# A change to a kernel

A Trainium2 kernel in Tile. Each change is traced through the code before it is run; then its result is given, and at the end why.

## The inputs

The reference program's inputs, by name, type and shape:

~~~text
x: float32 [16, 256, 32, 32]
L0_conv_w_proj: float32 [256, 768]
L0_conv_b_proj: float32 [768]
L0_conv_w_out: float32 [256, 256]
L0_conv_b_out: float32 [256]
L1_conv_gn1_w: float32 [256]
L1_conv_gn1_b: float32 [256]
L1_conv_gn2_w: float32 [256]
L1_conv_gn2_b: float32 [256]
L1_conv_qkv_w: float32 [768, 256]
L1_conv_proj_w: float32 [256, 256]
L1_conv_proj_b: float32 [256]
L1_conv_phys_bias: float32 [1, 8, 1, 1]
L1_conv_mlp_w1: float32 [1024, 256]
L1_conv_mlp_b1: float32 [1024]
L1_conv_mlp_w2: float32 [256, 1024]
L1_conv_mlp_b2: float32 [256]
~~~

## The kernel

This version passes the check below.

~~~python
from contextlib import ExitStack
import concourse.bass as bass
import concourse.tile as tile
from concourse import mybir
from concourse.masks import make_identity
from concourse._compat import with_exitstack
F32 = mybir.dt.float32
I32 = mybir.dt.int32
AF = mybir.ActivationFunctionType
ALU = mybir.AluOpType
AX = mybir.AxisListType
P = 128
GROUPS = 32
EPS = 1e-5
HEADS0, D0 = 4, 64
HEADS1, D1 = 8, 32
TB = 512
HALF = P // 2
DEN_MAX = 1e25
DEN_MIN = 1e-20
class Later:
    def __init__(self):
        self.queue = []
    def after(self, steps, fn):
        self.queue.append([steps, fn])
    def tick(self):
        due = []
        for q in self.queue:
            q[0] -= 1
        due = [q for q in self.queue if q[0] <= 0]
        self.queue = [q for q in self.queue if q[0] > 0]
        for _, fn in due:
            fn()
    def flush(self):
        while self.queue:
            self.tick()
@with_exitstack
def kernel_body(
    ctx: ExitStack,
    tc: tile.TileContext,
    x: bass.AP,
    w_proj: bass.AP,
    b_proj: bass.AP,
    w_out: bass.AP,
    b_out: bass.AP,
    gn1_w: bass.AP,
    gn1_b: bass.AP,
    gn2_w: bass.AP,
    gn2_b: bass.AP,
    qkv_wT: bass.AP,
    proj_wT: bass.AP,
    proj_b: bass.AP,
    phys_bias: bass.AP,
    mlp_w1T: bass.AP,
    mlp_b1: bass.AP,
    mlp_w2T: bass.AP,
    mlp_b2: bass.AP,
    out: bass.AP,
):
    nc = tc.nc
    B, C, S = x.shape
    HID = mlp_w1T.shape[1]
    CC = C // P
    SB = S // P
    NT = S // TB
    HC = HID // P
    GSZ = C // GROUPS
    const = ctx.enter_context(tc.tile_pool(name="const", bufs=1))
    wp = const.tile([P, CC, 3, HEADS0, D0], F32, name="wp")
    for t in (1, 0, 2):
        for cc in range(CC):
            (nc.gpsimd if cc else nc.scalar).dma_start(
                wp[:, cc, t],
                w_proj[cc * P : (cc + 1) * P, :].rearrange(
                    "p (h t d) -> p t h d", t=3, d=D0
                )[:, t],
            )
    bp = b_proj.rearrange("(g i t d) -> i t d g", i=2, t=3, d=D0)
    bqk = const.tile([P, 3, HEADS0 // 2], F32, name="bqk")
    for i in range(2):
        for t in range(3):
            nc.gpsimd.dma_start(bqk[i * D0 : (i + 1) * D0, t, :], bp[i, t])
    pb = const.tile([P, HEADS1], F32, name="pb")
    nc.gpsimd.dma_start(pb, phys_bias.partition_broadcast(P))
    def load_vec(v, n, name):
        t = const.tile([P, n], F32, name=name)
        nc.gpsimd.dma_start(t, v.rearrange("(c p) -> p c", p=P))
        return t
    bo = load_vec(b_out, CC, "bo")
    g1w = load_vec(gn1_w, CC, "g1w")
    g1b = load_vec(gn1_b, CC, "g1b")
    g2w = load_vec(gn2_w, CC, "g2w")
    g2b = load_vec(gn2_b, CC, "g2b")
    pjb = load_vec(proj_b, CC, "pjb")
    m1b = load_vec(mlp_b1, HC, "m1b")
    m2b = load_vec(mlp_b2, CC, "m2b")
    def load_mat(w, name):
        k, n = w.shape
        t = const.tile([P, k // P, n], F32, name=name)
        nc.scalar.dma_start(t, w.rearrange("(c p) n -> p c n", p=P))
        return t
    wo = load_mat(w_out, "wo")
    wq = load_mat(qkv_wT, "wq")
    wpj = load_mat(proj_wT, "wpj")
    w1 = load_mat(mlp_w1T, "w1")
    w2 = load_mat(mlp_w2T, "w2")
    ident = const.tile([P, P], F32, name="ident")
    make_identity(nc, ident)
    gind = const.tile([P, P // GSZ], F32, name="gind")
    nc.vector.tensor_reduce(
        gind, ident.rearrange("p (g j) -> p g j", j=GSZ), AX.X, ALU.add
    )
    gavg = const.tile([P, P // GSZ, GSZ], F32, name="gavg")
    nc.vector.tensor_scalar(
        gavg,
        gind.unsqueeze(2).to_broadcast([P, P // GSZ, GSZ]),
        1.0 / GSZ,
        None,
        ALU.mult,
    )
    gavg = gavg.rearrange("p g j -> p (g j)")
    mhalf = const.tile([P, CC], F32, name="mhalf")
    nc.gpsimd.memset(mhalf, -0.5)
    ones = const.tile([P, D0], F32, name="ones")
    nc.gpsimd.memset(ones, 1.0)
    ebias = const.tile([P, HEADS1], F32, name="ebias")
    nc.scalar.activation(ebias, pb, AF.Exp)
    eones = const.tile([P, HEADS1, D1], F32, name="eones")
    nc.vector.tensor_copy(eones, ebias.unsqueeze(2).to_broadcast([P, HEADS1, D1]))
    bvo = const.tile([P, CC], F32, name="bvo")
    in_range = const.tile([P, 1], I32, name="in_range")
    with ExitStack() as first:
        first_pass(
            first, tc, x, out,
            dict(
                wp=wp, bqk=bqk, pb=pb, bo=bo, g1w=g1w, g1b=g1b, g2w=g2w,
                g2b=g2b, pjb=pjb, m1b=m1b, m2b=m2b, wo=wo, wq=wq, wpj=wpj, w1=w1,
                w2=w2, ident=ident, gavg=gavg, mhalf=mhalf, ones=ones, eones=eones,
                bvo=bvo,
                in_range=in_range,
            ),
        )
    good = nc.values_load(in_range[0:1, 0:1], min_val=0, max_val=1)
    with tc.If(good == 0):
        with ExitStack() as again:
            general_pass(
                again, tc, x, out,
                dict(
                    wp=wp, bqk=bqk, pb=pb, bo=bo, g1w=g1w, g1b=g1b, g2w=g2w,
                    g2b=g2b, pjb=pjb, m1b=m1b, m2b=m2b, wo=wo, wq=wq, wpj=wpj, w1=w1,
                    w2=w2, ident=ident, gavg=gavg, mhalf=mhalf, b_proj=b_proj,
                ),
            )
def first_pass(ctx, tc, x, out, k):
    nc = tc.nc
    B, C, S = x.shape
    CC, SB, NT = C // P, S // P, S // TB
    HC = k["w1"].shape[2] // P
    later = Later()
    act = ctx.enter_context(tc.tile_pool(name="act", bufs=1))
    work = ctx.enter_context(tc.tile_pool(name="work", bufs=2))
    small = ctx.enter_context(tc.tile_pool(name="small", bufs=2))
    ps_s = ctx.enter_context(
        tc.tile_pool(name="ps_s", bufs=1, space=bass.MemoryType.PSUM)
    )
    ps_a = ctx.enter_context(
        tc.tile_pool(name="ps_a", bufs=2, space=bass.MemoryType.PSUM)
    )
    turn, kept = [0], set()
    dram = ctx.enter_context(
        tc.tile_pool(name="dram", bufs=4, space=bass.MemoryType.DRAM)
    )
    def wide(name, n=None):
        while n is None:
            if turn[0] not in kept:
                n = turn[0]
            turn[0] = (turn[0] + 1) % 3
        return ps_s.tile([P, 2, TB], F32, tag=f"s{n}", name=name)
    def bank(name):
        return ps_a.tile([P, TB], F32, tag="acc", name=name)
    dsum, isum = (act.tile([P, 4 * TB // P], F32, name=n) for n in ("dsum", "isum"))
    for tot in (dsum, isum):
        nc.gpsimd.memset(tot, 0.0)
    def load_x(b):
        t = act.tile([P, CC, S], F32, tag="x", name=f"x_{b}", bufs=3)
        for cc in range(CC):
            nc.sync.dma_start(t[:, cc, :], x[b, cc * P : (cc + 1) * P, :])
        return t
    cols = [P]
    def product(o, w, r, **flags):
        for c0 in range(0, P, cols[0]):
            sl = slice(c0, c0 + cols[0])
            nc.tensor.matmul(o[sl], w[:, sl], r, **flags)
    def denominators(key, d, n, waits, then):
        w = 4 * TB // P
        spread = work.tile([P, w], F32, tag="spread", name=f"sp_{key}", bufs=2)
        row = dram.tile([4 * TB // n, n], F32, tag="row", name=f"row_{key}", bufs=4)
        full = work.tile([P, CC * TB], F32, tag="full", name=f"rd_{key}", bufs=1)[:, :n]
        nc.sync.dma_start(spread, d[::32].rearrange("p (a b) -> p a b", b=w))
        def invert():
            inverse = work.tile([P, w], F32, tag="inverse", name=f"inv_{key}", bufs=2)
            nc.vector.reciprocal(inverse, spread)
            nc.sync.dma_start(row.rearrange("r (a b) -> (r a) b", b=w), inverse)
            nc.gpsimd.tensor_add(dsum, dsum, spread)
            nc.gpsimd.tensor_add(isum, isum, inverse)
            num = P * n // (4 * TB)
            for r in range(P // num):
                nc.sync.dma_start(
                    full[r * num : (r + 1) * num], row[r].partition_broadcast(num)
                )
            later.after(waits[1], lambda: then(full))
        later.after(waits[0], invert)
    def den_copy(key, den):
        d = work.tile([P, TB], F32, tag="d", name=f"d_{key}", bufs=1)
        nc.scalar.copy(d, den)
        return d
    def attention_a(b, qT, kT, v, project):
        key, D, lag = f"a_{b}", D0, 2
        items = [(t, c) for t in range(NT) for c in range(CC)]
        units = [(i, kb) for i in range(len(items)) for kb in range(SB)]
        res = act.tile([P, CC, S], F32, tag="res", name=f"res_{key}")
        accs, held, sums = {}, {}, {}
        def scores(i, kb):
            t, c = items[i]
            s = wide(f"s_{key}_{i}_{kb}")
            for g in range(2):
                for h in range(0, P, HALF):
                    nc.tensor.matmul(
                        s[h : h + HALF, g, :],
                        kT[g * D : (g + 1) * D, c, kb * P + h : kb * P + h + HALF],
                        qT[g * D : (g + 1) * D, c, t * TB : (t + 1) * TB],
                        start=True,
                        stop=True,
                    )
            e = work.tile([P, 2, TB], F32, tag="e", name=f"e_{key}_{i}_{kb}", bufs=8)
            nc.scalar.activation(e, s, AF.Exp, scale=float(D) ** -0.5)
            return i, kb, e
        def weigh(i, kb, e):
            t, c = items[i]
            if kb == 0:
                if i % 2:
                    kept.add(2)
                    acc = wide(f"acc_{key}_{i}", 2)
                    accs[i] = [acc[:, h, :] for h in range(2)]
                else:
                    accs[i] = [bank(f"acc_{key}_{i}_{h}") for h in range(2)]
            for h in range(2):
                for g in range(2):
                    nc.tensor.matmul(
                        accs[i][h][g * D : (g + 1) * D, :],
                        v[h * HALF : (h + 1) * HALF, kb, c * 2 + g],
                        e[h * HALF : (h + 1) * HALF, g, :],
                        start=(kb == 0),
                        stop=(kb == SB - 1),
                    )
            if kb == 0:
                held[i] = e
                return
            if kb == 1:
                sums[i] = work.tile([P, 2, TB], F32, tag="es", name=f"es_{key}_{i}", bufs=4)
            nc.vector.tensor_add(sums[i], held[i] if kb == 1 else sums[i], e)
            if kb == SB - 1:
                r = res[:, c, t * TB : (t + 1) * TB]
                one, two = accs.pop(i)
                nc.scalar.copy(r, one)
                nc.vector.tensor_add(r, r, two)
                kept.discard(2)
                if c == CC - 1:
                    later.after(1, lambda: normalise(t))
        def normalise(t):
            half = TB // 2
            den = wide(f"den_{key}_{t}")[:, 0, :]
            for c in range(CC):
                for g in range(2):
                    for h in range(2):
                        j = (2 * g + h) * 32
                        nc.tensor.matmul(
                            den[j : j + 32, c * half : (c + 1) * half],
                            k["ones"][:, :32],
                            sums[t * CC + c][:, g, h * half : (h + 1) * half],
                            start=True,
                            stop=True,
                        )
            denominators(
                f"{key}_{t}", den_copy(f"{key}_{t}", den), CC * TB,
                (2, 5) if t < NT - 1 else (1, 1),
                lambda full: scale(t, full),
            )
        def scale(t, full):
            r = res[:, :, t * TB : (t + 1) * TB]
            halves = [
                y.rearrange(form, c=CC, h=2)
                for y, form in ((r, "p c (h q) -> p c h q"), (full, "p (h c q) -> p c h q"))
            ]
            nc.vector.tensor_mul(halves[0], *halves)
            later.after(1 if t < NT - 1 else 4, lambda: project(t, res))
        cols[0] = 32
        pending = []
        for n, u in enumerate(units):
            pending.append(scores(*u))
            if n >= lag:
                weigh(*pending.pop(0))
            yield
        for p in pending:
            weigh(*p)
            if p is pending[-1]:
                cols[0] = P
            yield
    def attention_b(b, qT, kT, v, project):
        key, D = f"b_{b}", D1
        G = P // D
        items = [(t, c) for c in range(CC) for t in range(NT)]
        units = [(i, kb) for i in range(len(items)) for kb in range(SB)]
        res = {}
        accs, held, sums = {}, {}, {}
        def scores(i, kb):
            t, c = items[i]
            tiles = [wide(f"s_{key}_{i}_{kb}_{n}") for n in range(G // 2)]
            for g in range(G):
                for h in range(0, P, HALF):
                    nc.tensor.matmul(
                        tiles[g // 2][h : h + HALF, g % 2, :],
                        kT[g * D : (g + 1) * D, c, kb * P + h : kb * P + h + HALF],
                        qT[g * D : (g + 1) * D, c, t * TB : (t + 1) * TB],
                        start=True,
                        stop=True,
                    )
            es = []
            for n, s in enumerate(tiles):
                e = work.tile(
                    [P, 2, TB], F32, tag="e", name=f"e_{key}_{i}_{kb}_{n}", bufs=8
                )
                nc.scalar.activation(e, s, AF.Exp, scale=float(D) ** -0.5)
                es.append(e)
            return i, kb, es
        def weigh(i, kb, es):
            t, c = items[i]
            if kb == 0:
                accs[i] = bank(f"acc_{key}_{i}")
            for g in range(G):
                nc.tensor.matmul(
                    accs[i][g * D : (g + 1) * D, :],
                    v[:, kb, c * G + g],
                    es[g // 2][:, g % 2, :],
                    start=(kb == 0),
                    stop=(kb == SB - 1),
                )
            if kb == 0:
                held[i] = es
                return
            if kb == 1:
                sums[i] = [
                    work.tile([P, 2, TB], F32, tag="es", name=f"es_{key}_{i}_{n}", bufs=4)
                    for n in range(G // 2)
                ]
            for n, e in enumerate(es):
                d = sums[i][n]
                nc.vector.tensor_add(d, held[i][n] if kb == 1 else d, e)
            if kb == SB - 1:
                if t not in res:
                    res[t] = act.tile(
                        [P, CC, TB], F32, tag="res1" if t else "res", name=f"res_{key}_{t}"
                    )
                r = res[t][:, c, :]
                nc.scalar.copy(r, accs.pop(i))
                last = i == len(items) - 1
                later.after(1 if last else 2, lambda: normalise(i, r, last))
        def normalise(i, r, last):
            t, c = items[i]
            den = bank(f"den_{key}_{i}")
            for g in range(G):
                nc.tensor.matmul(
                    den[g * D : (g + 1) * D, :],
                    k["eones"][:, c * G + g],
                    sums[i][g // 2][:, g % 2, :],
                    start=True,
                    stop=True,
                )
            denominators(
                f"{key}_{i}", den_copy(f"{key}_{i}", den), TB,
                ((3, 5) if b + 1 < B else (1, 1)) if last else (2, 2),
                lambda full: scale(i, r, last, full),
            )
        def scale(i, r, last, full):
            t, c = items[i]
            nc.vector.tensor_mul(r, r, full)
            if c == CC - 1:
                wait = (10 if b + 1 < B else 1) if last else 1
                later.after(wait, lambda: project(t, res[t]))
        cols[0] = D
        pending = None
        for u in units:
            now = scores(*u)
            if pending:
                weigh(*pending)
            pending = now
            yield
        weigh(*pending)
        yield
        cols[0] = P
    def out_proj(key, w, nk, src, bias, xs, t, stats):
        ps = wide(f"{key}_{t}")
        for co in range(CC):
            for kc in range(nk):
                product(
                    ps[:, co, :],
                    w[:, kc, co * P : (co + 1) * P],
                    src(kc),
                    start=(kc == 0),
                    stop=(kc == nk - 1),
                )
        for co in range(CC):
            y = xs[:, co, t * TB : (t + 1) * TB]
            nc.vector.scalar_tensor_tensor(
                y, ps[:, co, :], bias[:, co : co + 1], y, ALU.add, ALU.add
            )
            if stats is not None:
                nc.vector.bn_stats(stats[:, co, t, :], y)
    def group_norm(key, src, stats, gw, gb, tag, out_tile, wait):
        st = {}
        def averages(name, src):
            ps = wide(name)
            if cols[0] == P:
                product(ps[:, 0, :CC], k["gavg"], src, start=True, stop=True)
                return [(slice(0, P), ps[:, 0, :CC])]
            halves = [slice(h, h + HALF) for h in range(0, P, HALF)]
            for n, sl in enumerate(halves):
                nc.tensor.matmul(
                    ps[sl, n, :CC], k["gavg"][sl, sl], src[sl], start=True, stop=True
                )
            return [(sl, ps[sl, n, :CC]) for n, sl in enumerate(halves)]
        def means():
            mv = small.tile([P, CC, 2], F32, tag="mv", name=f"mv_{key}")
            for cc in range(CC):
                nc.vector.bn_aggr(mv[:, cc, :], stats[:, cc].rearrange("p t k -> p (t k)"))
            mean_c = small.tile([P, CC], F32, tag="mean_c", name=f"mean_c_{key}")
            nc.vector.tensor_copy(mean_c, mv[:, :, 0])
            st.update(mv=mv, mean_c=mean_c)
            later.after(wait, variances)
        def variances():
            mean = small.tile([P, CC], F32, tag="mean", name=f"mean_{key}")
            for sl, ps in averages(f"gm_{key}", st["mean_c"]):
                nc.vector.tensor_copy(mean[sl], ps)
            dv = small.tile([P, CC], F32, tag="dv", name=f"dv_{key}")
            nc.vector.tensor_sub(dv, st["mean_c"], mean)
            nc.vector.tensor_mul(dv, dv, dv)
            tv = small.tile([P, CC], F32, tag="tv", name=f"tv_{key}")
            nc.vector.tensor_add(tv, dv, st["mv"][:, :, 1])
            st.update(mean=mean, tv=tv)
            later.after(1 if cols[0] == P else 2, apply)
        def apply():
            rstd = small.tile([P, CC], F32, tag="rstd", name=f"rstd_{key}")
            for sl, ps in averages(f"gv_{key}", st["tv"]):
                nc.vector.tensor_scalar(rstd[sl], ps, EPS, None, ALU.add)
            nc.gpsimd.tensor_tensor(rstd, rstd, k["mhalf"], ALU.pow)
            a = small.tile([P, CC], F32, tag="ga", name=f"ga_{key}")
            nc.vector.tensor_mul(a, rstd, gw)
            ma = small.tile([P, CC], F32, tag="gma", name=f"gma_{key}")
            nc.vector.tensor_mul(ma, st["mean"], a)
            c = small.tile([P, CC], F32, tag="gc", name=f"gc_{key}")
            nc.vector.tensor_sub(c, gb, ma)
            y = act.tile([P, CC, S], F32, tag=tag, name=f"gn_{key}")
            out_tile.append(y)
            for t in range(NT):
                sl = slice(t * TB, (t + 1) * TB)
                for cc in range(CC):
                    nc.vector.tensor_scalar(
                        y[:, cc, sl], src[:, cc, sl],
                        a[:, cc : cc + 1], c[:, cc : cc + 1], ALU.mult, ALU.add,
                    )
        means()
    def qkv(key, D, src, weights, b_qk, v_scale, qT, kT, v_dst):
        def qk(ch, which, t):
            ps = wide(f"qk_{key}_{ch}_{which}_{t}")[:, 0]
            for cc in range(CC):
                product(
                    ps,
                    weights(cc, which)[:, ch * P : (ch + 1) * P],
                    src[:, cc, t * TB : (t + 1) * TB],
                    start=(cc == 0),
                    stop=(cc == CC - 1),
                )
            d = (kT if which else qT)[:, ch, t * TB : (t + 1) * TB]
            if b_qk is None:
                nc.scalar.copy(d, ps)
            else:
                nc.scalar.activation(
                    d, ps, AF.Identity, bias=b_qk[:, which, ch : ch + 1]
                )
        def v(n):
            ps = wide(f"v_{key}_{n}")[:, 0]
            for i in range(2):
                sb = 2 * n + i
                for cc in range(CC):
                    product(
                        ps[:, i * C : (i + 1) * C],
                        src[:, cc, sb * P : (sb + 1) * P],
                        weights(cc, 2),
                        start=(cc == 0),
                        stop=(cc == CC - 1),
                    )
            d = v_dst[:, 2 * n : 2 * n + 2]
            ps = ps.rearrange("p (b h d) -> p b h d", b=2, d=D)
            if v_scale is None:
                nc.scalar.copy(d, ps)
            else:
                nc.vector.tensor_mul(
                    d, ps, v_scale.unsqueeze(1).to_broadcast([P, 2, C // D, D])
                )
        return (
            [
                lambda ch=ch, which=which, t=t: qk(ch, which, t)
                for ch in range(CC) for which in (1, 0) for t in range(NT)
            ],
            [lambda n=n: v(n) for n in range(SB // 2)],
        )
    def qkv_0(b, xb):
        q = act.tile([P, CC, S], F32, tag="q0", name=f"q0_{b}")
        kk = act.tile([P, CC, S], F32, tag="k0", name=f"k0_{b}")
        v = act.tile([P, SB, HEADS0, D0], F32, tag="v0", name=f"v0_{b}")
        return (q, kk, v), qkv(
            f"a{b}", D0, xb,
            lambda cc, which: k["wp"][:, cc, which].rearrange("p h d -> p (h d)"),
            k["bqk"], None, q, kk, v,
        )
    def qkv_1(b, xn):
        q = act.tile([P, CC, S], F32, tag="q1", name=f"q1_{b}")
        kk = act.tile([P, CC, S], F32, tag="k1", name=f"k1_{b}")
        v = act.tile([P, SB, HEADS1, D1], F32, tag="v1", name=f"v1_{b}")
        return (q, kk, v), qkv(
            f"b{b}", D1, xn,
            lambda cc, which: k["wq"][:, cc, which * C : (which + 1) * C],
            None, k["eones"], q, kk, v,
        )
    def attention_0(b, qkv_tiles, xb, norm):
        q, kk, v = qkv_tiles
        stats = small.tile([P, CC, NT, 6], F32, tag="st0", name=f"st0_{b}", bufs=2)
        def project(t, res):
            out_proj(
                f"o{b}", k["wo"], CC,
                lambda kc: res[:, kc, t * TB : (t + 1) * TB],
                k["bvo"], xb, t, stats,
            )
            if t == NT - 1:
                norm(stats)
        return attention_a(b, q, kk, v, project)
    def attention_1(b, qkv_tiles, xb, norm):
        q, kk, v = qkv_tiles
        stats = small.tile([P, CC, NT, 6], F32, tag="st1", name=f"st1_{b}", bufs=2)
        def project(t, res):
            out_proj(
                f"j{b}", k["wpj"], CC,
                lambda kc: res[:, kc, :],
                k["pjb"], xb, t, stats,
            )
            if t == NT - 1:
                norm(stats)
        return attention_b(b, q, kk, v, project)
    def mlp(b, xb, hn):
        gs = {}
        def hidden(t, hc):
            ps = wide(f"m1_{b}_{t}_{hc}")[:, 0, :]
            for cc in range(CC):
                nc.tensor.matmul(
                    ps,
                    k["w1"][:, cc, hc * P : (hc + 1) * P],
                    hn[0][:, cc, t * TB : (t + 1) * TB],
                    start=(cc == 0),
                    stop=(cc == CC - 1),
                )
            g = work.tile([P, TB], F32, tag="g", name=f"g_{b}_{t}_{hc}", bufs=16)
            nc.scalar.activation(g, ps, AF.Gelu, bias=k["m1b"][:, hc : hc + 1])
            gs[t, hc] = g
        def reduce(t, co, half):
            n = TB // 2
            ps = wide(f"m2_{b}_{t}_{co}_{half}")[:, 0, :n]
            for hc in range(HC):
                product(
                    ps,
                    k["w2"][:, hc, co * P : (co + 1) * P],
                    gs[t, hc][:, half * n : (half + 1) * n],
                    start=(hc == 0),
                    stop=(hc == HC - 1),
                )
            y = xb[:, co, t * TB + half * n : t * TB + (half + 1) * n]
            nc.vector.scalar_tensor_tensor(
                y, ps, k["m2b"][:, co : co + 1], y, ALU.add, ALU.add
            )
            if half:
                nc.sync.dma_start(
                    out[b, co * P : (co + 1) * P, t * TB : (t + 1) * TB],
                    xb[:, co, t * TB : (t + 1) * TB],
                )
        return (
            [lambda t=t, hc=hc: hidden(t, hc) for t in range(NT) for hc in range(HC)],
            [
                lambda t=t, co=co, half=half: reduce(t, co, half)
                for t in range(NT) for co in range(CC) for half in range(2)
            ],
        )
    def run(stage, fill=None):
        for n, _ in enumerate(stage):
            later.tick()
            if fill and n in fill:
                fill[n]()
    def run_pieces(pieces):
        for piece in pieces:
            piece()
            later.tick()
    xs = {0: load_x(0)}
    tiles0, (first_qk, first_v) = qkv_0(0, xs[0])
    run_pieces(first_qk + first_v)
    def fold_bias():
        ps = wide("bvo")[:, 0, :]
        for co in range(CC):
            for kc in range(CC):
                nc.tensor.matmul(
                    ps[:, co : co + 1],
                    k["wo"][:, kc, co * P : (co + 1) * P],
                    k["bqk"][:, 2, kc : kc + 1],
                    start=(kc == 0),
                    stop=(kc == CC - 1),
                )
        nc.vector.tensor_add(k["bvo"], ps[:, :CC], k["bo"])
    later.after(2, fold_bias)
    hidden, outputs = [], []
    last = NT * CC * SB - 1
    for b in range(B):
        if b + 1 < B:
            xs[b + 1] = load_x(b + 1)
        xn = []
        run(
            attention_0(
                b, tiles0, xs[b],
                lambda st, b=b, xn=xn: group_norm(
                    f"g{b}", xs[b], st, k["g1w"], k["g1b"], "res", xn, 3
                ),
            )
        )
        first = []
        if b + 1 < B:
            tiles0, (first_qk, first_v) = qkv_0(b + 1, xs[b + 1])
            first = first_qk + first_v
        run_pieces(first if b == 0 else hidden)
        later.flush()
        tiles1, (qk, v) = qkv_1(b, xn[0])
        n = len(qk) // CC
        run_pieces(qk[:n] + v)
        fill = dict(zip((0, 1, 2, 4), qk[n:]))
        rest = outputs + (first if b > 0 else [])
        end = []
        if b == B - 1:
            rest, end = rest[:4], rest[4:]
        for m, piece in enumerate(rest):
            fill[5 + m * (last - 5) // (len(rest) - 1)] = piece
        hn = []
        run(
            attention_1(
                b, tiles1, xs[b],
                lambda st, b=b, hn=hn: group_norm(
                    f"h{b}", xs[b], st, k["g2w"], k["g2b"], "q1", hn,
                    4 if b + 1 < B else 2,
                ),
            ),
            fill,
        )
        run_pieces(end)
        hidden, outputs = mlp(b, xs[b], hn)
    later.flush()
    run_pieces(hidden + outputs)
    ok = small.tile([P, 2], F32, name="ok", bufs=1)
    for j, (what, most) in enumerate(((dsum, DEN_MAX), (isum, 1.0 / DEN_MIN))):
        top = small.tile([P, 1], F32, tag="top", name=f"top_{j}")
        nc.vector.tensor_reduce(top, what, AX.X, ALU.add)
        nc.vector.tensor_scalar(ok[:, j : j + 1], top, most, None, ALU.is_le)
    both = small.tile([P, 1], F32, name="both", bufs=1)
    nc.vector.tensor_mul(both, ok[:, 0:1], ok[:, 1:2])
    row = bank("ok_row")
    nc.tensor.transpose(row[0:1, :P], both, k["ident"])
    least = small.tile([P, 1], F32, name="least", bufs=1)
    nc.vector.tensor_reduce(least[0:1], row[0:1, :P], AX.X, ALU.min)
    nc.vector.tensor_copy(k["in_range"][0:1], least[0:1])
def general_pass(ctx, tc, x, out, k):
    nc = tc.nc
    B, C, S = x.shape
    CC, SB, NT, QT = C // P, S // P, S // TB, TB // P
    HC = k["w1"].shape[2] // P
    act = ctx.enter_context(tc.tile_pool(name="g_act", bufs=1))
    work = ctx.enter_context(tc.tile_pool(name="g_work", bufs=2))
    small = ctx.enter_context(tc.tile_pool(name="g_small", bufs=2))
    ps_s = ctx.enter_context(
        tc.tile_pool(name="g_ps_s", bufs=2, space=bass.MemoryType.PSUM)
    )
    ps_m = ctx.enter_context(
        tc.tile_pool(name="g_ps_m", bufs=4, space=bass.MemoryType.PSUM)
    )
    bv = small.tile([P, HEADS0, D0], F32, name="bv", bufs=1)
    nc.gpsimd.dma_start(
        bv,
        k["b_proj"].rearrange("(h t d) -> t h d", t=3, d=D0)[2].partition_broadcast(P),
    )
    pbs = small.tile([P, HEADS1], F32, name="pbs", bufs=1)
    nc.vector.tensor_scalar(pbs, k["pb"], float(D1) ** 0.5, None, ALU.mult)
    def mm_tile(name):
        return ps_m.tile([P, TB], F32, tag="mm", name=name)
    def attention(key, H, D, qA, kA, vA, scale, bias, resT):
        nb = H // qA.shape[1]
        per = P // D
        for t in range(NT):
            tb = slice(t * TB, (t + 1) * TB)
            for h in range(H):
                lo, sl = (h % nb) * 64, h // nb
                nm = small.tile([P, QT], F32, tag="nm", name=f"nm_{key}_{t}_{h}")
                for j in range(QT):
                    qb = t * QT + j
                    s = ps_s.tile([P, NT, TB], F32, tag="s", name=f"m_{key}_{t}_{h}_{j}")
                    for u in range(NT):
                        nc.tensor.matmul(
                            s[:, u, :],
                            qA[lo : lo + D, sl, qb * P : (qb + 1) * P],
                            kA[lo : lo + D, sl, u * TB : (u + 1) * TB],
                            start=True,
                            stop=True,
                        )
                    nc.vector.tensor_reduce(
                        nm[:, j : j + 1], s, AX.XY, ALU.max, negate=True
                    )
                row = mm_tile(f"row_{key}_{t}_{h}")
                for j in range(QT):
                    nc.tensor.transpose(
                        row[0:1, j * P : (j + 1) * P], nm[:, j : j + 1], k["ident"]
                    )
                d = qA[lo + D : lo + D + 1, sl, tb]
                if bias is None:
                    nc.vector.tensor_copy(d, row[0:1, :])
                else:
                    nc.vector.tensor_scalar(
                        d, row[0:1, :], pbs[0:1, h : h + 1], None, ALU.subtract
                    )
                acc = mm_tile(f"acc_{key}_{t}_{h}")
                for kb in range(SB):
                    s = ps_s.tile([P, NT, TB], F32, tag="s", name=f"w_{key}_{t}_{h}_{kb}")
                    nc.tensor.matmul(
                        s[:, 0, :],
                        kA[lo : lo + D + 1, sl, kb * P : (kb + 1) * P],
                        qA[lo : lo + D + 1, sl, tb],
                        start=True,
                        stop=True,
                    )
                    e = work.tile([P, TB], F32, tag="e", name=f"e_{key}_{t}_{h}_{kb}")
                    nc.scalar.activation(
                        e, s[:, 0, :], AF.Exp, scale=scale,
                        bias=0.0 if bias is None else bias[:, h : h + 1],
                    )
                    nc.tensor.matmul(
                        acc[: 2 * D, :],
                        vA[:, kb, h].rearrange("p o d -> p (o d)"),
                        e,
                        start=(kb == 0),
                        stop=(kb == SB - 1),
                    )
                rden = work.tile([P, TB], F32, tag="rden", name=f"rden_{key}_{t}_{h}")
                nc.vector.reciprocal(rden[:D, :], acc[D : 2 * D, :])
                r0 = (h % per) * D
                nc.vector.tensor_mul(
                    resT[r0 : r0 + D, h // per, tb], acc[:D, :], rden[:D, :]
                )
    def out_proj(key, w, nk, src, bias, xs, t, stats):
        for co in range(CC):
            ps = mm_tile(f"{key}_{t}_{co}")
            for kc in range(nk):
                nc.tensor.matmul(
                    ps,
                    w[:, kc, co * P : (co + 1) * P],
                    src(kc),
                    start=(kc == 0),
                    stop=(kc == nk - 1),
                )
            y = xs[:, co, t * TB : (t + 1) * TB]
            nc.vector.scalar_tensor_tensor(
                y, ps, bias[:, co : co + 1], y, ALU.add, ALU.add
            )
            if stats is not None:
                nc.vector.bn_stats(stats[:, co, t, :], y)
    def group_norm(key, src, stats, gw, gb):
        def tiny(name):
            return small.tile([P, CC], F32, tag=name, name=f"{name}_{key}")
        mv = small.tile([P, CC, 2], F32, tag="mv", name=f"mv_{key}")
        for cc in range(CC):
            nc.vector.bn_aggr(mv[:, cc, :], stats[:, cc].rearrange("p t k -> p (t k)"))
        mean_c, mean, dv, sq, tv = (tiny(n) for n in ("mean_c", "mean", "dv", "sq", "tv"))
        ve, rstd, a, ma, c = (tiny(n) for n in ("ve", "rstd", "a", "ma", "c"))
        nc.vector.tensor_copy(mean_c, mv[:, :, 0])
        ps = mm_tile(f"gm_{key}")
        nc.tensor.matmul(ps[:, :CC], k["gavg"], mean_c, start=True, stop=True)
        nc.vector.tensor_copy(mean, ps[:, :CC])
        nc.vector.tensor_sub(dv, mean_c, mean)
        nc.vector.tensor_mul(sq, dv, dv)
        nc.vector.tensor_add(tv, sq, mv[:, :, 1])
        ps2 = mm_tile(f"gv_{key}")
        nc.tensor.matmul(ps2[:, :CC], k["gavg"], tv, start=True, stop=True)
        nc.vector.tensor_scalar(ve, ps2[:, :CC], EPS, None, ALU.add)
        nc.gpsimd.tensor_tensor(rstd, ve, k["mhalf"], ALU.pow)
        nc.vector.tensor_mul(a, rstd, gw)
        nc.vector.tensor_mul(ma, mean, a)
        nc.vector.tensor_sub(c, gb, ma)
        y = act.tile([P, CC, S], F32, tag="gn", name=f"gn_{key}")
        for cc in range(CC):
            nc.vector.tensor_scalar(
                y[:, cc, :], src[:, cc, :],
                a[:, cc : cc + 1], c[:, cc : cc + 1], ALU.mult, ALU.add,
            )
        return y
    def qkv(key, H, D, src, weights, b_qk, b_v):
        nb, per = (1, 2) if D == 64 else (2, 4)
        qA = act.tile([P, H // nb, S], F32, tag="qA", name=f"qA_{key}")
        kA = act.tile([P, H // nb, S], F32, tag="kA", name=f"kA_{key}")
        vA = act.tile([P, SB, H, 2, D], F32, tag="vA", name=f"vA_{key}")
        for i in range(nb):
            nc.gpsimd.memset(kA[i * 64 + D : i * 64 + D + 1], 1.0)
        nc.gpsimd.memset(vA[:, :, :, 1, :], 1.0)
        for ch in range(CC):
            for which, dst in ((0, qA), (1, kA)):
                for t in range(NT):
                    ps = mm_tile(f"qk_{key}_{ch}_{which}_{t}")
                    for cc in range(CC):
                        nc.tensor.matmul(
                            ps,
                            weights(cc, which)[:, ch * P : (ch + 1) * P],
                            src[:, cc, t * TB : (t + 1) * TB],
                            start=(cc == 0),
                            stop=(cc == CC - 1),
                        )
                    for i in range(per):
                        h = ch * per + i
                        lo = (h % nb) * 64
                        d = dst[lo : lo + D, h // nb, t * TB : (t + 1) * TB]
                        p = ps[i * D : (i + 1) * D, :]
                        if b_qk is None:
                            nc.vector.tensor_copy(d, p)
                        else:
                            bias = b_qk[i * D : (i + 1) * D, which, ch : ch + 1]
                            nc.vector.tensor_scalar(d, p, bias, None, ALU.add)
        for sb in range(SB):
            ps = mm_tile(f"v_{key}_{sb}")
            for cc in range(CC):
                nc.tensor.matmul(
                    ps[:, :C],
                    src[:, cc, sb * P : (sb + 1) * P],
                    weights(cc, 2),
                    start=(cc == 0),
                    stop=(cc == CC - 1),
                )
            psv = ps[:, :C].rearrange("p (h d) -> p h d", d=D)
            if b_v is None:
                nc.vector.tensor_copy(vA[:, sb, :, 0, :], psv)
            else:
                nc.vector.tensor_tensor(vA[:, sb, :, 0, :], psv, b_v, ALU.add)
        return qA, kA, vA
    with tc.For_i(0, B, 1) as b:
        xb = act.tile([P, CC, S], F32, tag="x", name="gx")
        nc.sync.dma_start(
            xb, x[bass.ds(b, 1)].rearrange("o (c p) s -> p (o c) s", p=P)
        )
        res = act.tile([P, CC, S], F32, tag="res", name="gres")
        st = small.tile([P, CC, NT, 6], F32, tag="st", name="gst0")
        attention(
            "ga", HEADS0, D0,
            *qkv(
                "ga", HEADS0, D0, xb,
                lambda cc, which: k["wp"][:, cc, which].rearrange("p h d -> p (h d)"),
                k["bqk"], bv,
            ),
            float(D0) ** -0.5, None, res,
        )
        for t in range(NT):
            out_proj(
                "go", k["wo"], CC, lambda kc: res[:, kc, t * TB : (t + 1) * TB],
                k["bo"], xb, t, st,
            )
        xn = group_norm("gg", xb, st, k["g1w"], k["g1b"])
        res1 = act.tile([P, CC, S], F32, tag="res", name="gres1")
        st1 = small.tile([P, CC, NT, 6], F32, tag="st", name="gst1")
        attention(
            "gb", HEADS1, D1,
            *qkv(
                "gb", HEADS1, D1, xn,
                lambda cc, which: k["wq"][:, cc, which * C : (which + 1) * C],
                None, None,
            ),
            float(D1) ** -0.5, k["pb"], res1,
        )
        for t in range(NT):
            out_proj(
                "gj", k["wpj"], CC, lambda kc: res1[:, kc, t * TB : (t + 1) * TB],
                k["pjb"], xb, t, st1,
            )
        hn = group_norm("gh", xb, st1, k["g2w"], k["g2b"])
        for t in range(NT):
            g = act.tile([P, HC, TB], F32, tag="g", name=f"gg_{t}")
            for hc in range(HC):
                ps = mm_tile(f"gm1_{t}_{hc}")
                for cc in range(CC):
                    nc.tensor.matmul(
                        ps,
                        k["w1"][:, cc, hc * P : (hc + 1) * P],
                        hn[:, cc, t * TB : (t + 1) * TB],
                        start=(cc == 0),
                        stop=(cc == CC - 1),
                    )
                nc.scalar.activation(
                    g[:, hc, :], ps, AF.Gelu, bias=k["m1b"][:, hc : hc + 1]
                )
            out_proj("gm2", k["w2"], HC, lambda kc: g[:, kc, :], k["m2b"], xb, t, None)
        nc.sync.dma_start(
            out[bass.ds(b, 1)].rearrange("o (c p) s -> p (o c) s", p=P), xb
        )
def kernel(**inputs):
    import numpy as _np
    import concourse.bacc as _bacc
    import concourse.tile as _tile
    from concourse import mybir as _mybir
    from concourse.bass_utils import run_bass_kernel_spmd as _run
    x = _np.asarray(inputs["x"])
    B, C, H, W = x.shape
    given = {"x": x.reshape(B, C, H * W)}
    for name in (
        "L0_conv_w_proj", "L0_conv_b_proj", "L0_conv_w_out", "L0_conv_b_out",
        "L1_conv_gn1_w", "L1_conv_gn1_b", "L1_conv_gn2_w", "L1_conv_gn2_b",
        "L1_conv_qkv_w", "L1_conv_proj_w", "L1_conv_proj_b", "L1_conv_phys_bias",
        "L1_conv_mlp_w1", "L1_conv_mlp_b1", "L1_conv_mlp_w2", "L1_conv_mlp_b2",
    ):
        a = _np.asarray(inputs[name])
        if name in ("L1_conv_qkv_w", "L1_conv_proj_w", "L1_conv_mlp_w1", "L1_conv_mlp_w2"):
            a = a.T
        elif name == "L1_conv_phys_bias":
            a = a.reshape(-1)
        given[name] = a
    nc = _bacc.Bacc("TRN2", target_bir_lowering=False, num_devices=1)
    arrays, args = {}, []
    for name, a in given.items():
        a = _np.ascontiguousarray(a)
        arrays[f"in_{name}_dram"] = a
        args.append(nc.dram_tensor(f"in_{name}_dram", a.shape, _mybir.dt.from_np(a.dtype), kind="ExternalInput").ap())
    args.append(nc.dram_tensor("out_0_dram", (B, C, H * W), F32, kind="ExternalOutput").ap())
    with _tile.TileContext(nc) as tc:
        kernel_body(tc, *args)
    r = _run(nc, [arrays], core_ids=[0])
    return r.results[0]["out_0_dram"].reshape(B, C, H, W)
~~~

## The check

Each version is built for the chip and then run in the instruction-level simulator with its race detector on. The run must end, and the outputs must be finite and agree with the reference within bounds. A version can fail by a data race, a semaphore race, a deadlock, NaN or inf, wrong values, a read of memory that it has not written, or a refusal by the build. The simulator fills memory that was never written with NaN and refuses most reads of bytes that still belong to an earlier tile. Tile gives a tile its slot at its first write; tiles of one tag take their slots in the order in which the code first writes them, while other ready work may be reordered; a deadlock over slots is found when the kernel is built.

## Change 1, to the kernel above

~~~diff
--- before.py
+++ after.py
@@ -166,15 +166,17 @@
     ps_a = ctx.enter_context(
         tc.tile_pool(name="ps_a", bufs=2, space=bass.MemoryType.PSUM)
     )
-    turn, kept = [0], set()
     dram = ctx.enter_context(
         tc.tile_pool(name="dram", bufs=4, space=bass.MemoryType.DRAM)
     )
+    order, kept = [0, 1, 2], set()
+    def use(n):
+        order.remove(n)
+        order.append(n)
     def wide(name, n=None):
-        while n is None:
-            if turn[0] not in kept:
-                n = turn[0]
-            turn[0] = (turn[0] + 1) % 3
+        if n is None:
+            n = next(m for m in order if m not in kept)
+        use(n)
         return ps_s.tile([P, 2, TB], F32, tag=f"s{n}", name=name)
     def bank(name):
         return ps_a.tile([P, TB], F32, tag="acc", name=name)
@@ -222,6 +224,8 @@
         accs, held, sums = {}, {}, {}
         def scores(i, kb):
             t, c = items[i]
+            if kb == 0 and i % 2:
+                kept.add(2)
             s = wide(f"s_{key}_{i}_{kb}")
             for g in range(2):
                 for h in range(0, P, HALF):
@@ -239,7 +243,6 @@
             t, c = items[i]
             if kb == 0:
                 if i % 2:
-                    kept.add(2)
                     acc = wide(f"acc_{key}_{i}", 2)
                     accs[i] = [acc[:, h, :] for h in range(2)]
                 else:
@@ -264,7 +267,8 @@
                 one, two = accs.pop(i)
                 nc.scalar.copy(r, one)
                 nc.vector.tensor_add(r, r, two)
-                kept.discard(2)
+                if i % 2:
+                    kept.discard(2)
                 if c == CC - 1:
                     later.after(1, lambda: normalise(t))
         def normalise(t):
@@ -283,7 +287,7 @@
                         )
             denominators(
                 f"{key}_{t}", den_copy(f"{key}_{t}", den), CC * TB,
-                (2, 5) if t < NT - 1 else (1, 1),
+                (2, 7) if t < NT - 1 else (1, 1),
                 lambda full: scale(t, full),
             )
         def scale(t, full):
@@ -298,12 +302,14 @@
         pending = []
         for n, u in enumerate(units):
             pending.append(scores(*u))
+            if n == len(units) - 1:
+                break
             if n >= lag:
                 weigh(*pending.pop(0))
             yield
-        for p in pending:
-            weigh(*p)
-            if p is pending[-1]:
+        while pending:
+            weigh(*pending.pop(0))
+            if not pending:
                 cols[0] = P
             yield
     def attention_b(b, qT, kT, v, project):
@@ -557,7 +563,7 @@
                 norm(stats)
         return attention_b(b, q, kk, v, project)
     def mlp(b, xb, hn):
-        gs = {}
+        gs, held, slot = {}, [], []
         def hidden(t, hc):
             ps = wide(f"m1_{b}_{t}_{hc}")[:, 0, :]
             for cc in range(CC):
@@ -571,10 +577,17 @@
             g = work.tile([P, TB], F32, tag="g", name=f"g_{b}_{t}_{hc}", bufs=16)
             nc.scalar.activation(g, ps, AF.Gelu, bias=k["m1b"][:, hc : hc + 1])
             gs[t, hc] = g
-        def reduce(t, co, half):
+        def reduce(t, co, half, part):
             n = TB // 2
-            ps = wide(f"m2_{b}_{t}_{co}_{half}")[:, 0, :n]
-            for hc in range(HC):
+            if part == 0:
+                held.append(wide(f"m2_{b}_{t}_{co}_{half}")[:, 0, :n])
+                kept.add(order[-1])
+                slot.append(order[-1])
+            else:
+                use(slot[-1])
+                kept.discard(slot.pop())
+            ps = held[-1]
+            for hc in range(part * HC // 2, (part + 1) * HC // 2):
                 product(
                     ps,
                     k["w2"][:, hc, co * P : (co + 1) * P],
@@ -582,6 +595,8 @@
                     start=(hc == 0),
                     stop=(hc == HC - 1),
                 )
+            if part == 0:
+                return
             y = xb[:, co, t * TB + half * n : t * TB + (half + 1) * n]
             nc.vector.scalar_tensor_tensor(
                 y, ps, k["m2b"][:, co : co + 1], y, ALU.add, ALU.add
@@ -594,19 +609,24 @@
         return (
             [lambda t=t, hc=hc: hidden(t, hc) for t in range(NT) for hc in range(HC)],
             [
-                lambda t=t, co=co, half=half: reduce(t, co, half)
+                lambda t=t, co=co, half=half, part=part: reduce(t, co, half, part)
                 for t in range(NT) for co in range(CC) for half in range(2)
+                for part in range(2)
             ],
         )
     def run(stage, fill=None):
         for n, _ in enumerate(stage):
+            pieces = fill.get(n, ()) if fill else ()
+            if n > last:
+                run_pieces(pieces, False)
             later.tick()
-            if fill and n in fill:
-                fill[n]()
-    def run_pieces(pieces):
+            if n <= last:
+                run_pieces(pieces, False)
+    def run_pieces(pieces, tick=True):
         for piece in pieces:
             piece()
-            later.tick()
+            if tick:
+                later.tick()
     xs = {0: load_x(0)}
     tiles0, (first_qk, first_v) = qkv_0(0, xs[0])
     run_pieces(first_qk + first_v)
@@ -645,14 +665,16 @@
         later.flush()
         tiles1, (qk, v) = qkv_1(b, xn[0])
         n = len(qk) // CC
-        run_pieces(qk[:n] + v)
-        fill = dict(zip((0, 1, 2, 4), qk[n:]))
+        run_pieces(qk[:n] + v[:1])
+        own = [v[1], qk[n], v[2], qk[n + 1], v[3], *qk[n + 2 :]]
+        fill = {m: [piece] for m, piece in enumerate(own)}
         rest = outputs + (first if b > 0 else [])
         end = []
         if b == B - 1:
-            rest, end = rest[:4], rest[4:]
+            rest, end = rest[:8], rest[8:]
         for m, piece in enumerate(rest):
-            fill[5 + m * (last - 5) // (len(rest) - 1)] = piece
+            at = len(own) + m * (last + 1 - len(own)) // max(1, len(rest) - 1)
+            fill.setdefault(at, []).append(piece)
         hn = []
         run(
             attention_1(
~~~

### Trace

1. Hunks in order.
 - `wide`: the rotating `turn` becomes `order`, a least-recently-used list over tags s0, s1, s2 (two PSUM banks each), with `kept` excluded.
 - `attention_a.scores`: `kept.add(2)` moves here from `weigh`; the discard becomes conditional on odd `i`.
 - `normalise`: waits (2, 5) become (2, 7) for the first t.
 - Tail of `attention_a`: `break` plus `while pending`.
 - `mlp.reduce`: each reduction is split into parts 0 and 1, holding its PSUM tile between them (`held`, `slot`, `kept`).
 - `run` and `run_pieces`: lists of pieces per step, and a different order past `last`.
 - Batch loop: v pieces 1 to 3 and the second half of qk move into the fill; `rest` is cut at 8.

2. Sizes. `ps[:, i * C : (i + 1) * C]` with two blocks in a 512-column bank, and a four-entry zip over the second half of qk, fit C=256, CC=2, NT=2, S=1024, SB=8. The 16 buffers of tag g fit NT*HC=16, so HC=8. `last` = 31. PSUM stays at 3*2+2 = 8 banks, with no new tag.

3. `wide` by hand. Start `[0,1,2]`: picks 0, order `[1,2,0]`; then 1, 2, 0. With kept={1} and order `[1,2,0]`: picks 2, order `[1,0,2]`, then 0. Can the two tiles of one `attention_b.scores` get the same slot? Each pick moves to the end, so the second pick is the other free slot. `next` finds nothing only if all three are kept, which needs three holders. The holders are `attention_a` (slot 2) and one open `reduce` pair, so this depends on step 7.

4. `attention_a` with lag 2. Units 8 to 15 are item 1.
 - At n=8 `scores(1,0)` adds 2 to kept; n=8 and n=9 use slots 0 and 1.
 - At n=9 `weigh(0,7)` finishes item 0. Would it drop the reservation? `if i % 2:` closes that, since i=0.
 - At n=10 `weigh(1,0)` calls `wide(..., 2)`; the previous s2 tile's reader, an Exp, was written before it.
 - At n=17 `weigh(1,7)` copies both halves and discards 2.
 - Item 3 repeats this: add at n=24, discard at step 33.
 Between add and discard every other `wide` call (scores, `project`) skips 2, so the accumulator keeps its banks.

5. Tail. At n=31 three units are pending (29, 30, 31). The old code weighed 29 and yielded, then 30, then 31. The new code breaks and does the same three, one yield each. Yields: 31+3 = 34, against 32+2 = 34. `cols[0] = P` still falls after the last weigh. The sequence is unchanged.

6. Wait of 7. `normalise(0)` fires in the tick of step 17, `invert` at 19, `scale` at 26, `project` at 27. Tag `full` has one buffer: does another denominator write it before 26? The previous batch's last `full` is written at step 2 and read at step 7. The next is t=1, whose `normalise` is at tick 33 and `invert` one tick later. 26 comes first, so no overlap. `project(0)` at 27 uses slot 0 or 1 while item 3 has 2 reserved. `res` for t=0 is a different column range from items 2 and 3.

7. `reduce`. Part 0 takes a tile, and `order[-1]` is its slot, because `use(n)` has just appended it. `range(part * HC // 2, ...)` gives hc 0–3, then 4–7. `start` is set only at hc=0, `stop` only at 7.
 - Does any first matmul clear the bits of the open sum? The Trainium skill's PSUM page says such a matmul clears the 2 KiB bank over the quadrants it writes. The held tile's two banks belong to a kept slot, and `bank` uses other banks, so nothing else starts a group there. Inside `product` with 32 columns, each quadrant starts once.
 - Part 1 reads `held[-1]` and pops its own slot. Pieces run in list order, so at most one pair is open.
 - Reductions run only in the fill of `attention_b`, in `end`, and after the final flush, never inside `attention_a`. So kept holds at most one slot there, and step 3's question closes with two slots free.
 - The evacuation `scalar_tensor_tensor` comes only after part 1, past `if part == 0: return`.

8. Placement of pairs. `own` has 7 pieces, so 25 steps remain.
 - Last batch (`rest[:8]`): at = 7 + m*25//7 = 7, 10, 14, 17, 21, 24, 28, 32. `attention_b` yields 33 times, n=0..32, so key 32 is run, before its tick. Four whole pairs are in the fill and four in `end`.
 - A middle batch: 16+12 = 28 pieces, at = 7 + m*25//27, from 7 to 32; shared keys are appended in order, so a part 0 stays ahead of its part 1.
 - First batch: `rest` is empty, the loop has no trip, and `max(1, ...)` is not reached.
 Is any pair split over a change of `cols`? `cols[0] = P` follows the last yield, after key 32. None is split.

9. The moved v pieces. Step n of `attention_b` does scores(n) and weigh(n-1), then the fill. v[0] writes kb 0–1 before the stage. v[1] runs after step 0 and kb 2 is weighed at step 3. v[2] runs after step 2 and kb 4 is weighed at step 5. v[3] runs after step 4 and kb 6 is weighed at step 7. Each write precedes its first read in the code, and Tile orders the read after the write.

10. The moved qk pieces. `items` runs c outermost, so chunk 1 of q1 and k1 is first read at unit 16. The pieces `qk[n:]` run after steps 1, 3, 5, 6.

11. Tag "res", one buffer. xn (from `group_norm`) has this tag, and so has `res_b_0`, first written by the copy in `weigh(0,7)` at step 8. Is xn still read after that? Its readers are the v and qk pieces; the last, `qk[n + 3]`, runs after step 6. 6 precedes 8, so the slot passes on with no later reader and no cycle. The margin is one free step, step 7.

12. Tags q1 and g. hn takes q1 in `apply`, which follows `project(1)`, itself after all scores. The last batch's `end` now gives 8 ticks: `invert` 1, `scale` 2, `project` 3, variances 5, `apply` 6. Only `hidden` consumes hn, and it runs after the flush. All 16 g tiles of a batch are written in `run_pieces(hidden)` before its reductions; the next batch's 16 follow the last part 1.

13. `run`'s names: `run_pieces` and `last` are closed over and bound before the first call of `run`. With `fill` None, `pieces` is `()`. `later.flush()` still precedes `xn[0]`. The final call runs whole pairs.

14. Forecast. The riskiest accesses are the PSUM sum held between parts, closed by `kept.add(order[-1])` with no second holder, and the late reads of xn, closed by the last one falling after step 6 and the overwrite at step 8. Both hold in the printed order, and no other place left a fault. The version is expected to pass; a small doubt remains over slot timing in the builder.

Verdict before the run: it passes the check (chance of passing: 91 in 100).

### Result

The version passed the check.

## Why change 1 passed

A near version deadlocked:

~~~text
DeadlockException: Deadlock detected!
Tile x_3_3591 (needed by I-3592, InstDMACopy from kernel.py::189) is waiting for a slot of tag 'x' of pool 'act' (bufs=3); all of that tag's slots are held by x_0_140, x_1_202, x_2_1641.
Tile s_a_0_1_5_364 (needed by I-365, InstMatmult from kernel.py::232) is waiting for a slot of tag 's2' of pool 'ps_s' (bufs=1); all of that tag's slots are held by acc_a_0_1_334.
Tile s_a_0_2_1_412 (needed by I-413, InstMatmult from kernel.py::232) is waiting for a slot of tag 's0' of pool 'ps_s' (bufs=1); all of that tag's slots are held by s_a_0_1_6_376.
[cut]
~~~

From that version to this one:

~~~diff
--- before.py
+++ after.py
@@ -268,5 +268,6 @@
                 nc.scalar.copy(r, one)
                 nc.vector.tensor_add(r, r, two)
-                kept.discard(2)
+                if i % 2:
+                    kept.discard(2)
                 if c == CC - 1:
                     later.after(1, lambda: normalise(t))
~~~

Likeliest place to break: the s2 reservation for an odd item of `attention_a`. `scores` now does `kept.add(2)` at n=8, with (1,0). With lag 2, `weigh(0,7)` runs at n=9 and reaches the discard while that reservation stands. `if i % 2:` is false for i=0, so 2 stays kept until `weigh(1,7)` at n=17.

The near version lacks that test. The discard at n=9 frees 2, so scores (1,2) at n=10 take s2, and `weigh(1,0)` then still puts `acc_a_0_1` on s2, leaving 2 at the end of `order`. Scores (1,3) and (1,4) take the other two slots, and (1,5) gets s2. The message names this pair: `s_a_0_1_5_364` waits for s2, held by `acc_a_0_1_334`. That sum also needs `weigh(1,5)`, which reads the Exp of those very scores, so neither can move. The waits of `s_a_0_2_1_412` and `x_3_3591` are likely consequences.

In the earlier passing kernel the discard was unconditional too, but `kept.add(2)` stood in `weigh` at kb 0, n=10, after the discard at n=9.

The deciding rule comes from the code and the message: a one-buffer tag's slot must not go to a tile whose completion the holder needs. The build found the cycle, so no program exists. The passing run is a simulator run; the chip was not run.

The trace in hindsight. Step 4 decided it: it asked whether item 0's finish drops the reservation at n=9, and closed it with `if i % 2:`, the line that the near version lacks. Recounted, one clause is false: step 1 says that the second half of qk moves into the fill, but it was there already, at steps 0, 1, 2 and 4, and only changes steps. The rest holds: 34 yields in step 5, 26 and 27 in step 6, keys 7 to 32 in step 8, step 6 before 8 in step 11. Step 12's "it runs after the flush" holds for the last batch, its subject; for the others `apply` comes at tick 23 of the next `attention_0`, ahead of `hidden`. Step 14 names two other accesses as riskiest, though the near version broke at step 4's. The pass settles step 14's doubt over slot timing in the builder.

To carry over. When a reservation is taken earlier in a software-pipelined loop, check that no release belonging to the preceding, still unfinished item runs between the take and its use.
